# A change to a kernel

A Trainium2 kernel in raw Bass. Each change is traced through the code before it is run; then its result is given, and at the end why.

## The inputs

From the reference program:

~~~python
kernel_name = 'mk_conv_preact_d4_conv_nchw192_6d5073'
~~~

The reference program's inputs, by name, type and shape:

~~~text
x: float32 [2, 192, 96, 96]
L0_conv_w_reduce: float32 [180, 192]
L0_conv_b_reduce: float32 [180]
L0_conv_w_offset: float32 [360, 180]
L0_conv_b_offset: float32 [360]
L0_conv_w_dcnw: float32 [180, 180, 3, 3]
L0_conv_b_dcnw: float32 [180]
L0_conv_w_dcnh: float32 [180, 180, 3, 3]
L0_conv_b_dcnh: float32 [180]
L0_conv_w_expand: float32 [192, 180]
L0_conv_b_expand: float32 [192]
L0_conv_w_attn: float32 [2, 180]
L0_conv_b_attn: float32 [2]
L1_conv_merge_w: float32 [192, 192, 1, 1]
L1_conv_merge_b: float32 [192]
L2_conv_Wk: float32 [192, 192]
L2_conv_Wv: float32 [192, 192]
L2_conv_Wr: float32 [192, 192]
L2_conv_Wo: float32 [192, 192]
L2_conv_ln_g: float32 [192]
L2_conv_ln_b: float32 [192]
L2_conv_w_decay: float32 [192]
L2_conv_u: float32 [192]
L3_conv_W_in: float32 [768, 192]
L3_conv_conv_w: float32 [384, 1, 4]
L3_conv_conv_b: float32 [384]
L3_conv_W_x: float32 [44, 384]
L3_conv_W_dt: float32 [384, 12]
L3_conv_b_dt: float32 [384]
L3_conv_A_log: float32 [384, 16]
L3_conv_D: float32 [384]
L3_conv_W_out: float32 [192, 384]
~~~

## The kernel

This version passes the check below. Parts that the changes do not touch are left out, as marked.

~~~python
import numpy as np
import concourse.bass as bass
from concourse import mybir
from concourse.alu_op_type import AluOpType as ALU
from contextlib import ExitStack
F32 = mybir.dt.float32
I32 = mybir.dt.int32
ACT = mybir.ActivationFunctionType
AX = mybir.AxisListType
DS = bass.DynSlice
B, C, CM, H, W = 2, 192, 180, 96, 96
HW = H * W
NG, TAPS, CG = 10, 9, 18
NT = HW // 128
WIN = 8
# ... lines 16 to 23 left out
HM = CM // 2
class Phase:
# ... lines 26 to 36 left out
    def sb(self, shape, dt=F32):
        return self.ctx.enter_context(self.nc.sbuf_tensor(self._name("t"), shape, dt))
    def ps(self, shape):
        return self.ctx.enter_context(self.nc.psum_tensor(self._name("p"), shape, F32))
    def sem(self):
        return self.ctx.enter_context(self.nc.semaphore(self._name("s")))
    def sems(self, n):
        return [self.sem() for _ in range(n)]
    def tick(self, eng, sem):
        if self.cell is None:
            self.cell = self.sb([1, 16])
        self.turn = (self.turn + 1) % 16
        eng.memset(self.cell[:, self.turn:self.turn + 1], 0.0).then_inc(sem, 1)
# ... lines 50 to 57 left out
def group_norm_terms(nc, k, ST, nseg, GN):
    with Phase(nc, k.fresh("gn")) as p:
# ... lines 60 to 63 left out
        V = p.sb([HC, 4])
# ... lines 65 to 67 left out
        with p.block() as blk:
            @blk.vector
            def _(e):
# ... lines 71 to 80 left out
                e.tensor_tensor(Q[:, :], D[:, :], MV[:, :, 1], ALU.add).then_inc(s_q, 1)
                e.wait_ge(s_var, 1).then_inc(s_var, -1)
                e.tensor_scalar(V[:, :], PV[:, 0:4], EPS, None, ALU.add).then_inc(s_e, 1)
                e.wait_ge(s_sd, 1).then_inc(s_sd, -1)
                e.reciprocal(GN[:, :, 0], V[:, :]).then_inc(s_v, 1)
# ... lines 86 to 95 left out
            def _(e):
                e.wait_ge(s_e, 1).then_inc(s_e, -1)
                e.activation(V[:, :], V[:, :], ACT.Sqrt).then_inc(s_sd, 1)
def load_constants(nc, k):
    with Phase(nc, "cst") as p:
        s = p.sem()
        with p.block() as blk:
            @blk.sync
            def _(e):
                n = 0
                for dst, src in k.const_loads:
                    e.dma_start(dst, src).then_inc(s, 16)
                    n += 16
                e.wait_ge(s, n).then_inc(s, -n)
def first_norm_and_projections(nc, k):
# ... lines 111 to 113 left out
    with Phase(nc, "in") as p:
        X = p.sb([HC, 4, HW])
        ST = p.sb([HC, 4, 18, 6])
        GN = p.sb([HC, 4, 2])
# ... lines 118 to 135 left out
        BR = p.sb([HM, 2])
        BO = p.sb([HM, 4])
# ... lines 138 to 161 left out
        with p.block() as blk:
            @blk.sync
            def _(e):
                for dst, src in ((WR[:, :, :], k.d["w_reduceT"].rearrange("(k p) o -> p k o", p=HC)),
# ... lines 166 to 168 left out
                    e.dma_start(dst, src).then_inc(s_w, 16)
                e.wait_ge(s_w, 96).then_inc(s_w, -96)
                for s in s_wr:
                    e.sem_inc(s, 1)
                e.wait_ge(s_z, 1).then_inc(s_z, -1)
# ... lines 174 to 176 left out
                for c, (b, r) in enumerate(chunks):
# ... lines 178 to 182 left out
                    for conv in range(2):
                        e.dma_start(k.d["sxd"][b, 3 * r:3 * r + 3, conv].rearrange("i k x -> k i x"),
                                    SX[:, q, conv, :].rearrange("k (i x) -> k i x", i=3)).then_inc(s_sx[q], 16)
# ... lines 186 to 190 left out
            def _(e):
                def norm(c):
                    b, r = chunks[c]
                    for ch in range(2):
                        e.activation(XN[:, c % 2, ch, :], X[:, 2 * b + ch, r * NP:(r + 1) * NP], ACT.Identity,
                                     bias=GN[:, 2 * b + ch, 1:2], scale=GN[:, 2 * b + ch, 0:1]).then_inc(s_xn, 1)
                e.wait_ge(s_wr[0], 1).then_inc(s_wr[0], -1)
                norm(0)
                for c in range(N):
# ... lines 200 to 202 left out
                    for h in range(2):
                        e.activation(XR[:, c % 2, h, :], PB[:, h, 0:NP], ACT.Identity,
                                     bias=BR[:, h:h + 1]).then_inc(s_xr, 1)
                    e.wait_ge(s_cy, 1).then_inc(s_cy, -1)
                    for h in range(2):
                        e.activation(SY[:, c % 2, h, :], PC[:, 2 + h, 0:NP], ACT.Identity,
                                     bias=BO[:, 2 + h:3 + h]).then_inc(s_sy, 1)
            @blk.tensor
            def _(e):
# ... lines 212 to 218 left out
                def offsets(c, tiles, sem):
# ... lines 220 to 223 left out
                    ins.then_inc(sem, 1)
                def turn(src, sem):
                    e.wait_ge(s_pt, 1).then_inc(s_pt, -1)
                    for r in range(RC):
                        for h in range(2):
                            o = (r % 2) * CM + h * HM
                            ins = e.transpose(PT[:, r // 2, o:o + HM], src[:, h, r * W:(r + 1) * W],
                                              k.ident[0:HM, 0:HM])
                    ins.then_inc(sem, 1)
# ... lines 233 to 244 left out
                for i in range(2):
                    ins = e.transpose(PT[0:1, i, 0:W], MX[:, i:i + 1], k.ident[0:W, 0:W])
                ins.then_inc(s_mt, 1)
            @blk.vector
            def _(e):
                e.memset(Z[:, :, :], 0.0).then_inc(s_z, 1)
                for q in range(2):
                    e.sem_inc(s_st1[q], 16)
                    e.sem_inc(s_sx[q], 32)
                    e.sem_inc(s_st2[q], 16)
                e.sem_inc(s_pt, 1)
                e.wait_ge(s_wr[2], 1).then_inc(s_wr[2], -1)
                for i in range(2):
                    e.tensor_tensor(BO[:, i:i + 1], BO[:, i:i + 1], KX[:, :], ALU.add).then_inc(s_v, 1)
                e.wait_ge(s_v, 2).then_inc(s_v, -2)
                for c in range(N):
# ... lines 261 to 263 left out
                    e.tensor_copy(XT[:, q, :].rearrange("p (u v) -> p u v", u=2), PTv).then_inc(s_pt, 1)
                    e.wait_ge(s_sx[q], 32).then_inc(s_sx[q], -32)
                    e.wait_ge(s_cx, 1).then_inc(s_cx, -1)
                    for h in range(2):
                        ins = e.scalar_tensor_tensor(out=SX[:, q, h, :], in0=PC[:, h, 0:NP], scalar=BO[:, h:h + 1],
                                                     in1=PXR[:, :], op0=ALU.add, op1=ALU.add)
                    ins.then_inc(s_o1, 1)
                    e.wait_ge(s_st2[q], 16).then_inc(s_st2[q], -16)
                    e.wait_ge(s_ty, 1).then_inc(s_ty, -1)
                    e.tensor_reduce(MM[:, 0, c:c + 1], PTv, AX.XY, ALU.max)
                    e.tensor_reduce(MM[:, 1, c:c + 1], PTv, AX.XY, ALU.min)
                    e.tensor_copy(OY[:, q, :].rearrange("p (u v) -> p u v", u=2), PTv).then_inc(s_o2, 1)
                    p.tick(e, s_pt)
                e.wait_ge(s_pt, 1).then_inc(s_pt, -1)
                e.tensor_reduce(MX[:, 0:1], MM[:, 0, :], AX.X, ALU.max)
                e.tensor_reduce(MX[:, 1:2], MM[:, 1, :], AX.X, ALU.min).then_inc(s_m, 1)
                e.wait_ge(s_mt, 1).then_inc(s_mt, -1)
                e.tensor_reduce(FL[:, 0:1], PT[0:1, 0, 0:W], AX.X, ALU.max).then_inc(s_v, 1)
                e.tensor_reduce(FL[:, 1:2], PT[0:1, 1, 0:W], AX.X, ALU.min).then_inc(s_v, 1)
                e.wait_ge(s_v, 2).then_inc(s_v, -2)
                e.tensor_scalar(FL[:, 2:3], FL[:, 0:1], FAR, None, ALU.is_gt).then_inc(s_v, 1)
                e.tensor_scalar(FL[:, 3:4], FL[:, 1:2], -FAR, None, ALU.is_lt).then_inc(s_v, 1)
                e.wait_ge(s_v, 2).then_inc(s_v, -2)
                e.tensor_tensor(FL[:, 2:3], FL[:, 2:3], FL[:, 3:4], ALU.max).then_inc(s_v, 1)
                e.wait_ge(s_v, 1).then_inc(s_v, -1)
                for i, (m, a) in enumerate(((NWIN - 1.0, 1.0), (-1.0, 1.0), (2.0, 0.0), (float(NT * NWIN), 0.0))):
                    e.tensor_scalar(FL[:, 4 + i:5 + i], FL[:, 2:3], m, a, ALU.mult, ALU.add).then_inc(s_v, 1)
                e.wait_ge(s_v, 4).then_inc(s_v, -4)
                e.tensor_copy(k.FLAG[:, :], FL[:, 4:8]).then_inc(s_v, 1)
                e.wait_ge(s_v, 1).then_inc(s_v, -1)
                for q in range(2):
                    e.wait_ge(s_st1[q], 16).then_inc(s_st1[q], -16)
                    e.wait_ge(s_sx[q], 32).then_inc(s_sx[q], -32)
                    e.wait_ge(s_st2[q], 16).then_inc(s_st2[q], -16)
def sample_and_convolve(nc, k):
    NB = 2 * NG
# ... lines 300 to 306 stand in the diff
    pieces.append(range(LEN * (NG - 1) // 128, NCK))
    with Phase(nc, "dc") as p:
# ... lines 309 to 320 stand in the diff
        FT = p.sb([HM, 2, 4, 128])
        QX = p.sb([W, 1])
# ... lines 323 to 332 stand in the diff
            nw = e.value_load(k.FLAG[0:1, 0:1], min_val=1, max_val=NWIN)
            for b in range(B):
                for y2 in range(NT // NRB):
                    with e.Fori(0, nw) as w:
                        body(b, y2, w)
        with p.block() as blk:
            @blk.sync
            def _(e):
                e.dma_start(WD[:, :, :, :], k.d["w_dcn"]).then_inc(s_w, 16)
                e.dma_start(QX[:, :], k.d["c_qx"]).then_inc(s_w, 16)
# ... lines 343 to 349 stand in the diff
                def tile_load(i, b, first):
                    e.dma_start(XW[:, i % 2, :, :], k.d["xrT"][b, DS(first, WIN + 2)].rearrange("r p c -> p r c"))\
# ... lines 352 to 368 stand in the diff
                        first = e.snap(near * (y + ((y * 43) >> 7)) + w * WIN + s0)
# ... lines 370 to 444 stand in the diff
                def sample(m):
                    i, j, g = m // NB % 2, m % NB, m % NG
                    if j == 0:
                        e.wait_ge(s_xw[i], 16).then_inc(s_xw[i], -16)
                    e.wait_ge(s_hx, 1).then_inc(s_hx, -1)
# ... lines 450 to 456 stand in the diff
                def turn_sum(i, conv):
                    for h in range(2):
# ... lines 459 to 482 stand in the diff
                        for u, c in enumerate(pieces[g]):
                            o = min(128, NG * LEN - 128 * c)
                            ins = e.matmul(PF[:, conv * CM:(conv + 1) * CM], VT[0:o, n % 2, u, :],
                                           WD[0:o, c, conv, :], start=(c == 0), stop=(c == NCK - 1),
                                           skip_group_check=True)
# ... lines 488 to 515 stand in the diff
                e.sem_inc(s_hyf, 2)
                e.sem_inc(s_ff, 1)
# ... lines 518 to 537 stand in the diff
                        e.wait_ge(s_hy, 1).then_inc(s_hy, -1)
                    e.wait_ge(s_t, 1).then_inc(s_t, -1)
                    hy = HY[:, i, :, :].rearrange("p c r -> p (c r)")[:, j * 72:(j + 1) * 72]
                    e.tensor_tensor(
                        Zt[:, n % 4, :].rearrange("p (b m i) -> p b m i", b=3, i=CG),
                        PT[n % 2][:, :, 0:432].rearrange("p b (m i) -> p b m i", i=CG),
                        hy.rearrange("p (b m) -> p b m", b=3).unsqueeze(3).to_broadcast([128, 3, 24, CG]),
# ... lines 545 to 586 stand in the diff
def mix_and_expand(nc, k):
    RC = 4
    NP = RC * W
    NCH = H // RC
    N = B * NCH
    RF, RG, RO = 6, 3, 4
    with Phase(nc, "mx") as p:
        FB = p.sb([HM, RF, 3, 4, 128])
        XI = p.sb([HC, RF, 2, NP])
        XO = p.sb([HC, RO, 2, NP])
        G0 = p.sb([HM, RG, 2, NP])
        G1 = p.sb([HM, RG, 2, NP])
        WE = p.sb([HM, 2, C])
        BE = p.sb([HC, 2])
        BD = p.sb([HM, 4])
        WA = p.sb([HM, 2, 2])
        BA = p.sb([1, 2])
        ON = p.sb([1, HM])
        O1 = p.sb([128, 1])
        MN = p.sb([HM, B, 4])
        FA = p.sb([HM, B, 2])
        L = p.sb([1, B, 2])
        LM = p.sb([1, B])
        AT = p.sb([HM, B, 2])
        BB = p.sb([HM, B, 2])
        PL = p.ps([HM, 512])
        PE = [p.ps([HC, 2, 512]) for _ in range(3)]
        (s_w, s_o1, s_mean, s_v, s_fa, s_l, s_lx, s_ex, s_at, s_ab, s_bb, s_g0, s_g1, s_pe, s_xo, s_bn) = p.sems(16)
        s_fb = p.sems(RF)
        s_xi = p.sems(RF)
        s_st = p.sems(RO)
        with p.block() as blk:
            @blk.sync
            def _(e):
                for dst, src in ((WE[:, :, :], k.d["w_expT"].rearrange("(h p) o -> p h o", p=HM)), (BE[:, :], k.d["b_expT"]),
                                 (BD[:, :], k.d["b_dcnT"]), (WA[:, :, :], k.d["w_attnT"].rearrange("(h p) o -> p h o", p=HM)),
                                 (BA[:, :], k.d["b_attn"]), (ON[:, :], k.d["c_ones"][0:1, 0:HM])):
                    e.dma_start(dst, src).then_inc(s_w, 16)
                def load(c):
                    b, r, q = c // NCH, c % NCH, c % RF
                    r0 = 1 + b * NT + 3 * r
# ... lines 628 to 630 left out
                    e.dma_start(FB[:, q, :, :, :], k.d["fd"][r0:r0 + 3].rearrange("y c (h p) x -> p y (c h) x", p=HM))\
# ... lines 632 to 637 left out
            def _(e):
# ... lines 639 to 641 left out
                def store(c):
                    b, r, q = c // NCH, c % NCH, c % RO
                    e.wait_ge(s_bn, c + 1)
                    e.dma_start(k.d["x1"][b, :, :, r * NP:(r + 1) * NP].rearrange("h p n -> p h n"), XO[:, q, :, :])\
                        .then_inc(s_st[q], 16)
                for c in range(N):
# ... lines 648 to 651 left out
                    for h in range(2):
                        ins = e.activation(G0[:, q, h, :].rearrange("p (y x) -> p y x", x=128), FB[:, c % RF, :, h, :],
                                           ACT.Identity, bias=BB[:, b, h:h + 1], scale=AT[:, b, 1:2])
# ... lines 655 to 659 left out
                for q in range(RO):
                    e.wait_ge(s_st[q], 16 * (N // RO))
            @blk.tensor
            def _(e):
                e.wait_ge(s_o1, 1)
                for b in range(B):
# ... lines 666 to 669 left out
                e.wait_ge(s_w, 96)
                e.wait_ge(s_fa, 1)
                for b in range(B):
# ... lines 673 to 677 left out
                e.matmul(PL[:, 16:20], ON[:, :], L[:, :, :], start=True, stop=True).then_inc(s_ab, 1)
# ... lines 679 to 689 left out
            def _(e):
# ... lines 691 to 696 left out
                e.wait_ge(s_w, 96)
                e.wait_ge(s_mean, 1)
                chained(e.scalar_tensor_tensor(out=MN[:, :, :], in0=PL[:, 0:8].rearrange("p (b i) -> p b i", b=B),
                                               scalar=1.0 / HW, in1=BD[:, :].unsqueeze(1).to_broadcast([HM, B, 4]),
                                               op0=ALU.mult, op1=ALU.add))
                e.tensor_tensor(FA[:, :, :], MN[:, :, 0:2], MN[:, :, 2:4], ALU.add).then_inc(s_fa, 1)
                e.wait_ge(s_l, 1)
                chained(e.tensor_tensor(L[:, :, :], PL[0:1, 8:12].rearrange("p (b i) -> p b i", b=B),
                                        BA[:, :].unsqueeze(1).to_broadcast([1, B, 2]), ALU.add))
                chained(e.tensor_reduce(LM[:, :], L[:, :, :], AX.X, ALU.max))
                e.tensor_tensor(L[:, :, :], L[:, :, :], LM[:, :].unsqueeze(2).to_broadcast([1, B, 2]), ALU.subtract)\
                    .then_inc(s_lx, 1)
                e.wait_ge(s_ex, 1)
                chained(e.tensor_reduce(LM[:, :], L[:, :, :], AX.X, ALU.add))
# ... lines 711 to 713 left out
                e.wait_ge(s_ab, 1)
# ... lines 715 to 731 left out
                def expand(c):
# ... lines 733 to 735 left out
                    if c >= RO:
                        e.wait_ge(s_st[q], 16 * (c // RO))
                    for m in range(2):
                        e.scalar_tensor_tensor(out=XO[:, q, m, :], in0=PE[c % 3][:, m, 0:NP], scalar=BE[:, m:m + 1],
                                               in1=XI[:, c % RF, m, :], op0=ALU.add, op1=ALU.add).then_inc(s_xo, 1)
# ... lines 741 to 754 left out
        with p.block() as blk:
            @blk.sync
            def _(e):
# ... lines 758 to 763 left out
                for q in range(RO):
                    e.wait_ge(s_st[q], 16 * (N // RO)).then_inc(s_st[q], -16 * (N // RO))
def edges_and_merge(nc, k):
# ... lines 767 to 770 left out
    with Phase(nc, "ed") as p:
        GN = p.sb([HC, 4, 2])
# ... lines 773 to 782 left out
        s_w, s_v, s_z, s_xn, s_t, s_e, s_pe, s_xo, s_bf, s_tf, s_x1f = p.sems(11)
        s_wr = p.sems(2)
        s_x1 = p.sems(4)
        s_st = p.sems(2)
# ... lines 787 to 789 left out
        def at(r, dy, dx, h):
# ... lines 791 to 793 left out
        with p.block() as blk:
            @blk.sync
            def _(e):
                e.dma_start(WM[:, :, :], k.d["w_mergeT"].rearrange("(h p) o -> p h o", p=HC)).then_inc(s_w, 16)
                e.dma_start(BM[:, :], k.d["b_mergeT"]).then_inc(s_w, 16)
                e.wait_ge(s_w, 32).then_inc(s_w, -32)
                for s in s_wr:
                    e.sem_inc(s, 1)
                for b in range(B):
# ... lines 803 to 808 left out
                    for r in range(NCH):
# ... lines 810 to 812 left out
                        e.dma_start(k.d["x2"][b, :, :, r * NP:(r + 1) * NP].rearrange("h p n -> p h n"), XO[:, q, :, :])\
                            .then_inc(s_st[q], 16)
                for q in range(2):
                    e.wait_ge(s_st[q], 16).then_inc(s_st[q], -16)
            @blk.scalar
            def _(e):
                e.wait_ge(s_z, 1).then_inc(s_z, -1)
                for b in range(B):
                    if b:
                        e.wait_ge(s_bf, 1).then_inc(s_bf, -1)
                    for i in range(4):
                        e.wait_ge(s_x1[i], 16).then_inc(s_x1[i], -16)
                        for h in range(2):
                            e.activation(XPv[:, h, 1 + i * QR:1 + (i + 1) * QR, 1:1 + W],
                                         X1[:, h, i * QR * W:(i + 1) * QR * W].rearrange("p (y x) -> p y x", x=W),
                                         ACT.Identity, bias=GN[:, 2 * b + h, 1:2],
                                         scale=GN[:, 2 * b + h, 0:1]).then_inc(s_xn, 1)
            @blk.gpsimd
            def _(e):
                e.memset(XP[:, :, :], 0.0).then_inc(s_z, 1)
                for c, (b, r) in enumerate(chunks):
# ... lines 834 to 843 left out
                    ins.then_inc(s_t, 1)
# ... lines 845 to 856 left out
            def _(e):
                e.wait_ge(s_wr[1], 1).then_inc(s_wr[1], -1)
                def merge(c):
# ... lines 860 to 862 left out
                    if c >= 2:
                        e.wait_ge(s_st[q], 16).then_inc(s_st[q], -16)
                    for m in range(2):
                        e.scalar_tensor_tensor(out=XO[:, q, m, :], in0=PE[q][:, m, 0:NP], scalar=BM[:, m:m + 1],
                                               in1=X1[:, m, r * NP:(r + 1) * NP],
                                               op0=ALU.add, op1=ALU.add).then_inc(s_v, 1)
# ... lines 869 to 872 left out
                for c, (b, r) in enumerate(chunks):
                    q = c % 2
                    e.wait_ge(s_t, 1).then_inc(s_t, -1)
                    for h in range(2):
                        e.tensor_tensor(T1[:, q, h, :], T1[:, q, h, :], T2[:, q, h, :], ALU.add).then_inc(s_v, 1)
# ... lines 878 to 892 left out
def wkv(nc, k):
# ... lines 894 to 898 left out
    RKV, RX, RE, REV = 3, 2, 3, 4
    yf_v = k.d["yfd"].rearrange("b h p n -> b (h p) n")
    yb_v = k.d["ybd"].rearrange("b h p n -> b (h p) n")
    with Phase(nc, "wk") as p:
        GN = p.sb([HC, 4, 2])
# ... lines 904 to 919 left out
        PP = [p.ps([128, 2, T]) for _ in range(2)]
# ... lines 921 to 928 left out
        s_st = p.sems(REV)
        def mirror(n):
            return 2 * (NCH - 1 - n // 2) + n % 2
        with p.block() as blk:
            @blk.sync
            def _(e):
                e.wait_ge(s_z, 1)
                for h in range(2):
                    for i, src in ((0, k.d["w_kT"]), (1, k.d["w_vT"])):
                        rows = src[h * HC:(h + 1) * HC, :]
                        e.dma_start(W1[:, i, h, :], rows[:, 0:128]).then_inc(s_w, 16)
                        e.dma_start(W2[:, i, 0, h, 0:64], rows[:, 128:C]).then_inc(s_w, 16)
                        e.dma_start(W2[:, i, 1, h, 64:128], rows[:, 128:C]).then_inc(s_w, 16)
                e.dma_start(EW[:, :], k.d["w_decayT"]).then_inc(s_w, 16)
                e.dma_start(U[:, :], k.d["uT"]).then_inc(s_w, 16)
# ... lines 944 to 953 left out
                def load_kv(n):
# ... lines 955 to 957 left out
                    src = k.d["kvd"][m]
                    if n - RKV < NF:
                        e.wait_ge(s_ks[q], 16 * ((n - RKV) // RKV + 1))
                    e.dma_start(KV[:, q, 0:4:3, :], src[:, 2:6:3, :]).then_inc(s_kl[q], 16)
                    e.dma_start(KV[:, q, 2:6:3, :], src[:, 0:4:3, :]).then_inc(s_kl[q], 16)
                    e.dma_start(KV[0:64, q, 1:5:3, :], src[64:128, 1:5:3, :]).then_inc(s_kl[q], 16)
                    e.dma_start(KV[64:128, q, 1:5:3, :], src[0:64, 1:5:3, :]).then_inc(s_kl[q], 16)
                def store_y(n):
# ... lines 966 to 968 left out
                    for dst, src in ((yf_v[b, 0:128, t0:t0 + T], EV[:, q, 0, :]),
# ... lines 970 to 972 left out
                        e.dma_start(dst, src).then_inc(s_st[q], 16)
# ... lines 974 to 987 left out
            def _(e):
# ... lines 989 to 996 left out
                def norm(n):
# ... lines 998 to 1001 left out
                    for d in range(2):
                        for h in range(2):
                            x = XI[:, q, 2 * d + h, ::-1] if d else XI[:, q, 2 * d + h, :]
                            ins = e.activation(XN[:, q, 2 * d + h, :], x, ACT.Identity,
                                               bias=GN[:, 2 * b + h, 1:2], scale=GN[:, 2 * b + h, 0:1])
                    ins.then_inc(s_xn, 1)
                def unload(n, i):
                    q = n % RKV
                    if i == 0 and n >= RKV:
                        e.wait_ge(s_ev, n - RKV + 1)
                        e.wait_ge(s_ks[q], 16 * ((n - RKV) // RKV + 1))
                    e.wait_ge(s_mm, 3 * n + i + 1)
                    e.activation(KV[:, q, 2 * i:2 * i + 2, :], PP[(3 * n + i) % 2][:, :, :], ACT.Copy).then_inc(s_kv, 1)
# ... lines 1015 to 1062 left out
            def _(e):
                e.wait_ge(s_w, 16 * 14)
                for n in range(NF):
                    q = n % RX
                    e.wait_ge(s_xn, n + 1)
                    for t in range(6):
# ... lines 1069 to 1072 left out
                        dst = PP[g % 2][:, t % 2, :]
# ... lines 1074 to 1175 left out
def gate_and_project(nc, k):
# ... lines 1177 to 1180 left out
    with Phase(nc, "gp") as p:
        GN = p.sb([HC, 4, 2])
# ... lines 1183 to 1195 left out
        GB = p.sb([HC, 2, 2])
        AV = p.sb([HC, HC])
        EP = p.sb([HC, 1])
        PR = p.ps([HC, 2, T])
# ... lines 1200 to 1202 left out
        (s_w, s_xn, s_r, s_sg, s_s, s_h, s_m, s_d, s_sq, s_var, s_ln, s_rs, s_hn, s_af, s_po, s_xo, s_bn, s_ep) = p.sems(18)
        s_xi = p.sems(RX)
        s_yy = p.sems(RY)
        s_st = p.sems(R2)
        with p.block() as blk:
# ... lines 1208 to 1236 left out
            def _(e):
                def norm(n):
# ... lines 1239 to 1242 left out
                    for h in range(2):
                        ins = e.activation(XN[:, n % R2, h, :], XI[:, n % RX, h, :], ACT.Identity,
                                           bias=GN[:, 2 * b + h, 1:2], scale=GN[:, 2 * b + h, 0:1])
# ... lines 1246 to 1263 left out
                def affine(n):
                    e.wait_ge(s_hn, n + 1)
                    for h in range(2):
                        ins = e.activation(HN[:, n % 3, h, :], HN[:, n % 3, h, :], ACT.Identity,
                                           bias=GB[:, h, 1:2], scale=GB[:, h, 0:1])
# ... lines 1269 to 1328 left out
            def _(e):
# ... lines 1330 to 1341 left out
                def scale(n):
# ... lines 1343 to 1380 left out
DI = 2 * C
ND = DI // 128
RK = 12
NS = 16
def mamba_inputs(nc, k):
    T = 512
    NCH = HW // T
    with Phase(nc, "mi") as p:
        GN = p.sb([HC, 4, 2])
# ... lines 1390 to 1401 left out
        PP = p.sb([128, 2, ND, T])
# ... lines 1403 to 1423 left out
        with p.block() as blk:
# ... lines 1425 to 1456 left out
            def _(e):
# ... lines 1458 to 1462 left out
                def norm(n):
                    b = n // NCH
                    e.wait_ge(s_xi[n % 3], 16).then_inc(s_xi[n % 3], -16)
                    for h in range(2):
                        ins = e.activation(XN[:, n % 3, h, :], XI[:, n % 3, h, :], ACT.Identity,
                                           bias=GN[:, 2 * b + h, 1:2], scale=GN[:, 2 * b + h, 0:1])
# ... lines 1469 to 1549 left out
            def _(e):
# ... lines 1551 to 1558 left out
                def conv(n):
# ... lines 1560 to 1617 left out
def mamba_scan(nc, k):
# ... lines 1619 to 1625 left out
    with Phase(nc, "ms") as p:
# ... lines 1627 to 1630 left out
        BR = p.sb([NS, 2, T])
        UT = p.sb([128, 2, TB, WT])
# ... lines 1633 to 1654 left out
        s_st = p.sems(2)
        with p.block() as blk:
            @blk.sync
            def _(e):
# ... lines 1659 to 1674 left out
                def spread(i):
# ... lines 1676 to 1679 left out
                    src = k.d["bcd"][b, NS + n, t0:t0 + T]
# ... lines 1681 to 1701 left out
            def _(e):
# ... lines 1703 to 1705 left out
                def unload(c, tb):
                    e.wait_ge(s_pt, TB * c + tb + 1)
                    e.activation(UT[:, c % 2, tb, :], PO[:, tb % 2, 0:WT], ACT.Copy).then_inc(s_ev, 1)
# ... lines 1709 to 1716 left out
                for i in range(N):
# ... lines 1718 to 1728 left out
                    for tb in range(TB):
                        ins = e.activation(BU[:, i % RT, tb, :], UT[:, c % 2, tb, 0:DI], ACT.Copy,
                                           scale=UT[:, c % 2, tb, DI + n:DI + n + 1])
# ... lines 1732 to 1873 left out
def program(nc, ins, out, phases=PHASES, kind="Internal"):
# ... lines 1875 to 1953 left out
    ins = {n: nc.dram_tensor(n, a.shape, mybir.dt.from_np(a.dtype), kind="ExternalInput").ap()
           for n, a in arrays.items()}
# ... lines 1956 to 1959 left out
~~~

## The check

Each version is built for the chip and then run in the instruction-level simulator with its race detector on. The run must end, and the outputs must be finite and agree with the reference within bounds. A version can fail by a data race, a semaphore race, a deadlock, NaN or inf, wrong values, a read of memory that it has not written, or a refusal by the build. The simulator fills memory that was never written with NaN and refuses most reads of bytes that still belong to an earlier tile. The race detector takes semaphore waits and drains, with what follows from them, as order. Queue order serves between TensorE's matmuls and transposes, except in the row-tile case below; on another engine it does not order a compute instruction's write after an earlier compute instruction's read, whatever the distance. It also counts as data races, when nothing orders them, two engines on one PSUM bank and 32-partition quadrant, reads included; two matmuls from different row tiles of one tiling mode into one bank and quadrant; and two Pool instructions in which different Q7 cores both read or both write the same 16 partitions, the cores being counted from each operand's start partition. A wait on an engine's compute instruction covers its earlier compute instructions. Most reads of SBUF or PSUM bytes last written under another tensor's name are refused, padding included.

## Change 1, to the kernel above

~~~diff
--- before.py
+++ after.py
@@ -300,7 +300,8 @@
     NRB = 4
     NBB = NB * NRB
     NPX = TAPS * 128
-    NHX, AHEAD = 8, 6
+    RP, AHEAD, LEAD = 8, 12, 6
+    EXTRA = AHEAD // 2
     HALF = WIN // 2 * CG
     LEN = TAPS * CG
     pieces = [range(LEN * g // 128, LEN * (g + 1) // 128) for g in range(NG - 1)]
@@ -309,12 +310,12 @@
         WD = p.sb([128, NCK, 2, CM])
         XW = p.sb([W, 2, WIN + 2, CM])
         OYT = p.sb([128, 2, CM])
-        TAB = p.sb([128, 2, WIN + 1])
-        BX = p.sb([W, 5, 2, NPX])
-        HX = p.sb([W, NHX, NPX])
+        TAB = p.sb([128, NRB, WIN + 1])
+        HX = p.sb([W, RP, 2, NPX])
         HY = p.sb([128, 2, CM, WIN])
-        V = p.sb([128, 2, CM, WIN])
+        V = p.sb([128, CM, WIN])
         Zt = p.sb([128, 4, WIN * LEN])
+        ZQ = p.sb([128, 2, 2 * TAPS, 2 * CG])
         VA = p.sb([128, 2, NG * LEN])
         VT = p.sb([128, 2, 2, 128])
         ACC = p.sb([128, NRB, 2, CM])
@@ -323,10 +324,11 @@
         PT = [p.ps([128, 3, 512]) for _ in range(2)]
         PR = p.ps([128, 512])
         PF = p.ps([128, 512])
-        s_w, s_hy, s_ab, s_hx, s_t, s_z, s_va, s_tr, s_vt, s_bxf, s_f, s_ff, s_out, s_fin, s_rw, s_hyf, s_pt, s_va2, s_half, s_qt, s_sum = p.sems(21)
+        (s_w, s_hy, s_ab, s_hx, s_t, s_z, s_va, s_tr, s_vt, s_free, s_f, s_ff, s_out, s_fin, s_rw, s_hyf, s_pt, s_va2,
+         s_half, s_qt, s_sum) = p.sems(21)
         s_xw = p.sems(2)
         s_row = p.sems(2)
-        s_bx = p.sems(5)
+        s_bx = p.sems(RP)
         s_wr = p.sems(2)
         s_st = p.sems(2)
         def loops(e, body):
@@ -343,7 +345,7 @@
                 e.wait_ge(s_w, 32).then_inc(s_w, -32)
                 for s in s_wr:
                     e.sem_inc(s, 1)
-                e.sem_inc(s_bxf, 5)
+                e.sem_inc(s_free, RP)
                 near = e.value_load(k.FLAG[0:1, 1:2], min_val=0, max_val=1)
                 s0 = e.value_load(k.FLAG[0:1, 2:3], min_val=0, max_val=2)
                 t0 = e.value_load(k.FLAG[0:1, 3:4], min_val=0, max_val=NT * NWIN)
@@ -352,17 +354,13 @@
                         .then_inc(s_xw[i % 2], 16)
                 def row_loads(i, b, ti, y):
                     e.dma_start(OYT[:, i % 2, :], k.oyd_v[b, DS(y, 1)].rearrange("a p c -> (a p) c")).then_inc(s_row[i % 2], 16)
-                    e.dma_start(TAB[:, i % 2, :],
+                    e.dma_start(TAB[:, i, :],
                                 k.d["c_tab"][DS(ti, 1)].rearrange("a p c -> (a p) c")).then_inc(s_row[i % 2], 16)
-                def pair_load(j2, b, y, q):
+                def pair_load(slot, b, y, q):
+                    e.wait_ge(s_free, 1).then_inc(s_free, -1)
                     src = k.d["sxd"][b, DS(y, 1)].rearrange("a c (q k) x -> (a c q) (k x)", q=5)
                     src = src[q:q + 1, :].partition_broadcast(W)
-                    e.dma_start(BX[:, j2 % 5, :, :].rearrange("p u n -> p (u n)"), src)\
-                        .then_inc(s_bx[j2 % 5], 16)
-                def store_tile(i, at, sem):
-                    e.wait_ge(s_out, 2).then_inc(s_out, -2)
-                    dst = k.d["fd"][DS(at, 1)].rearrange("y c (h p) x -> p (c h) (y x)", p=HM)
-                    e.dma_start(dst, FT[:, i % 2, :, :]).then_inc(sem, 16)
+                    e.dma_start(HX[:, slot, :, :].rearrange("p u n -> p (u n)"), src).then_inc(s_bx[slot], 16)
                 def body(b, y2, w):
                     for i in range(NRB):
                         y = y2 * NRB + i
@@ -370,75 +368,59 @@
                         ti = e.snap(t0 + w + y * NWIN)
                         row_loads(i, b, ti, y)
                         for q in range(10):
-                            e.wait_ge(s_bxf, 1).then_inc(s_bxf, -1)
+                            pair_load((10 * i + q) % RP, b, y, q)
                             if q == 0:
                                 tile_load(i, b, first)
-                            pair_load(q, b, y, q)
-                            if q == 6:
-                                done = b * NT + y if i else e.snap(((w + 15) >> 4) * NRB + (b * NT + y))
-                                last = (i - 1) % NRB
-                                store_tile(last, done, s_st[last % 2])
                 loops(e, body)
                 row_loads(0, 0, 0, 0)
-                e.wait_ge(s_bxf, 1).then_inc(s_bxf, -1)
-                tile_load(0, 0, 0)
-                pair_load(0, 0, 0, 0)
-                e.wait_ge(s_bxf, 1).then_inc(s_bxf, -1)
-                pair_load(1, 0, 0, 1)
-                e.wait_ge(s_bxf, 1).then_inc(s_bxf, -1)
-                pair_load(2, 0, 0, 2)
-                store_tile(NRB - 1, B * NT, s_fin)
-                e.wait_ge(s_fin, 16).then_inc(s_fin, -16)
-                e.wait_ge(s_bxf, 2).then_inc(s_bxf, -2)
+                for q in range(EXTRA):
+                    pair_load(q, 0, 0, q)
+                    if q == 0:
+                        tile_load(0, 0, 0)
+                e.wait_ge(s_free, RP - 3).then_inc(s_free, 3 - RP)
             @blk.scalar
             def _(e):
                 e.wait_ge(s_wr[0], 1).then_inc(s_wr[0], -1)
-                def hats(j, slot):
-                    q, u = (j // 2) % 5, j % 2
+                def hats(m):
+                    q, u = m // 2 % RP, m % 2
                     if u == 0:
                         e.wait_ge(s_bx[q], 16).then_inc(s_bx[q], -16)
-                    e.activation(BX[:, q, u, :], BX[:, q, u, :], ACT.Abs, bias=QX[:, 0:1]).then_inc(s_ab, 1)
+                    e.activation(HX[:, q, u, :], HX[:, q, u, :], ACT.Abs, bias=QX[:, 0:1]).then_inc(s_ab, 1)
                     e.wait_ge(s_ab, 1).then_inc(s_ab, -1)
-                    e.activation(HX[:, slot, :], BX[:, q, u, :], ACT.Relu, bias=1.0, scale=-1.0)\
-                        .then_inc(s_hx, 1)
+                    e.activation(HX[:, q, u, :], HX[:, q, u, :], ACT.Relu, bias=1.0, scale=-1.0).then_inc(s_hx, 1)
                 def row_weights(i, step):
                     o = slice(step // 2 * HM, step // 2 * HM + HM)
                     if step % 2 == 0:
-                        e.wait_ge(s_rw, 1).then_inc(s_rw, -1)
+                        e.wait_ge(s_rw, 2).then_inc(s_rw, -2)
                     if step == 0:
                         e.wait_ge(s_hyf, 1).then_inc(s_hyf, -1)
                     if step % 2 == 0:
-                        e.activation(V[:, i, o, :], V[:, i, o, :], ACT.Abs).then_inc(s_va2, 1)
+                        e.activation(V[:, o, :], V[:, o, :], ACT.Abs).then_inc(s_va2, 1)
                     else:
                         e.wait_ge(s_va2, 1).then_inc(s_va2, -1)
-                        e.activation(HY[:, i, o, :], V[:, i, o, :], ACT.Relu, bias=1.0, scale=-1.0).then_inc(s_hy, 1)
+                        e.activation(HY[:, i, o, :], V[:, o, :], ACT.Relu, bias=1.0, scale=-1.0).then_inc(s_hy, 1)
                 for step in range(4):
                     row_weights(0, step)
-                for j in range(AHEAD):
-                    hats(j, j)
-                def keep_sum(i, conv):
-                    if conv == 0:
-                        e.wait_ge(s_st[i], 16).then_inc(s_st[i], -16)
-                    e.activation(FT[:, i, 2 * conv:2 * conv + 2, :].rearrange("p h x -> p (h x)"), PR[0:HM, 256:512],
-                                 ACT.Copy).then_inc(s_out, 1)
+                for m in range(AHEAD):
+                    hats(m)
+                def store_tile(i, at, sem):
+                    e.wait_ge(s_out, 2).then_inc(s_out, -2)
+                    dst = k.d["fd"][DS(at, 1)].rearrange("y c (h p) x -> p (c h) (y x)", p=HM)
+                    e.dma_start(dst, FT[:, i % 2, :, :]).then_inc(sem, 16)
                 def body(b, y2, w):
                     for n in range(NBB):
-                        e.wait_ge(s_tr, 1).then_inc(s_tr, -1)
-                        if n % NG == 1:
-                            keep_sum((n - 11) // NB % 2, n // NG % 2 ^ 1)
-                        for u, c in enumerate(pieces[n % NG]):
-                            o = min(128, NG * LEN - 128 * c)
-                            ins = e.activation(VT[0:o, n % 2, u, :], PR[0:o, u * 128:(u + 1) * 128], ACT.Copy)
-                        ins.then_inc(s_vt, 1)
-                        m = (n + AHEAD) % NBB
-                        hats(m % NB, m % NHX)
-                        if 14 <= n % NB < 18:
-                            row_weights((n // NB + 1) % 2, n % NB - 14)
+                        i, j = n // NB, n % NB
+                        if j == 3:
+                            y = y2 * NRB + i
+                            done = b * NT + y if i else e.snap(((w + 15) >> 4) * NRB + (b * NT + y))
+                            store_tile((i - 1) % NRB, done, s_st[(i - 1) % 2])
+                        hats((n + AHEAD) % NBB)
+                        if j in (4, 5, 9, 10):
+                            row_weights((i + 1) % 2, (4, 5, 9, 10).index(j))
                 loops(e, body)
-                e.wait_ge(s_tr, 1).then_inc(s_tr, -1)
-                keep_sum(1, 1)
+                store_tile(NRB - 1, B * NT, s_fin)
+                e.wait_ge(s_fin, 16).then_inc(s_fin, -16)
                 e.wait_ge(s_hyf, 1).then_inc(s_hyf, -1)
-                e.wait_ge(s_st[0], 16).then_inc(s_st[0], -16)
             @blk.tensor
             def _(e):
                 e.wait_ge(s_wr[1], 1).then_inc(s_wr[1], -1)
@@ -450,7 +432,7 @@
                     for t in range(TAPS):
                         ky = t // 3
                         ins = e.matmul(PT[j % 2][:, t // 3, (t % 3) * 144:(t % 3 + 1) * 144],
-                                       HX[:, m % NHX, t * 128:(t + 1) * 128],
+                                       HX[:, m // 2 % RP, m % 2, t * 128:(t + 1) * 128],
                                        XW[:, i, ky:ky + WIN, g * CG:(g + 1) * CG],
                                        start=True, stop=True)
                     ins.then_inc(s_t, 1)
@@ -459,24 +441,27 @@
                         ins = e.transpose(PR[0:HM, (2 + h) * 128:(3 + h) * 128], ACC[:, i, conv, h * HM:(h + 1) * HM],
                                           k.ident[:, :])
                     return ins
-                sample(0)
-                sample(1)
-                for j in range(2, 4):
+                for m in range(2):
+                    sample(m)
+                for m in range(2, LEAD):
                     e.wait_ge(s_pt, 1).then_inc(s_pt, -1)
-                    sample(j)
+                    if m % 2:
+                        e.sem_inc(s_free, 1)
+                    sample(m)
+                e.wait_ge(s_pt, 1).then_inc(s_pt, -1)
                 def body(b, y2, w):
                     for n in range(NBB):
-                        j, m = n % NB, (n + 4) % NBB
+                        j = n % NB
                         conv, g = j // NG, j % NG
                         e.wait_ge(s_va, 1).then_inc(s_va, -1)
                         for u, c in enumerate(pieces[g]):
                             o = min(128, NG * LEN - 128 * c)
                             ins = e.transpose(PR[0:o, u * 128:(u + 1) * 128],
                                               VA[:, n // NG % 2, 128 * c:128 * c + o], k.ident[:, :])
-                        if g == 1:
-                            ins = turn_sum((n - 11) // NB % NRB, conv ^ 1)
+                        if g == 2:
+                            ins = turn_sum((n - 12) // NB % NRB, conv ^ 1)
                         ins.then_inc(s_tr, 1)
-                        sample(m)
+                        sample((n + LEAD) % NBB)
                         e.wait_ge(s_vt, 1).then_inc(s_vt, -1)
                         if g == 0:
                             e.wait_ge(s_ff, 1).then_inc(s_ff, -1)
@@ -488,28 +473,32 @@
                         if g == NG - 1:
                             ins.then_inc(s_f, 1)
                         elif j % 2 == 0:
-                            ins.then_inc(s_bxf, 1)
+                            ins.then_inc(s_free, 1)
                 loops(e, body)
                 e.wait_ge(s_ff, 1).then_inc(s_ff, -1)
                 turn_sum(NRB - 1, 1).then_inc(s_tr, 1)
-                e.wait_ge(s_hx, 2).then_inc(s_hx, -2)
+                e.wait_ge(s_hx, AHEAD - LEAD).then_inc(s_hx, LEAD - AHEAD)
                 e.wait_ge(s_va, 2).then_inc(s_va, -2)
             @blk.gpsimd
             def _(e):
                 def halve(n):
                     z = Zt[:, n % 4, :].rearrange("p (t m) -> p t m", t=TAPS)
                     if n >= 2:
-                        e.wait_ge(s_sum, 1).then_inc(s_sum, -1)
-                        e.sem_inc(s_va, 1)
+                        if n % 2:
+                            e.wait_ge(s_sum, 1).then_inc(s_sum, -1)
+                            e.sem_inc(s_va, 2)
+                        else:
+                            e.wait_ge(s_qt, 1).then_inc(s_qt, -1)
                     e.wait_ge(s_z, 1).then_inc(s_z, -1)
                     e.tensor_tensor(z[:, :, 0:HALF], z[:, :, 0:HALF], z[:, :, HALF:2 * HALF], ALU.add)\
                         .then_inc(s_half, 1)
                 def body(b, y2, w):
                     for n in range(NBB):
-                        halve(n + 4)
-                for n in range(4):
+                        halve(n + 5)
+                for n in range(5):
                     halve(n)
                 loops(e, body)
+                e.wait_ge(s_z, 1).then_inc(s_z, -1)
             @blk.vector
             def _(e):
                 e.sem_inc(s_st[0], 16)
@@ -518,20 +507,33 @@
                 e.memset(ACC[:, :, :, :], 0.0)
                 e.memset(k.SUM[:, :, :, :], 0.0)
                 e.memset(FT[:, :, :, :], 0.0).then_inc(s_out, 1)
-                def rows(i, h):
-                    if h == 0:
-                        e.wait_ge(s_row[i], 32).then_inc(s_row[i], -32)
-                    o = slice(h * HM, h * HM + HM)
-                    e.tensor_tensor(V[:, i, o, :], OYT[:, i, o].unsqueeze(2).to_broadcast([128, HM, WIN]),
-                                    TAB[:, i, 0:WIN].unsqueeze(1).to_broadcast([128, HM, WIN]), ALU.add)\
+                def rows(i, s):
+                    if s == 0:
+                        e.wait_ge(s_row[i % 2], 32).then_inc(s_row[i % 2], -32)
+                    o = slice(s * (CM // 4), (s + 1) * (CM // 4))
+                    e.tensor_tensor(V[:, o, :], OYT[:, i % 2, o].unsqueeze(2).to_broadcast([128, CM // 4, WIN]),
+                                    TAB[:, i, 0:WIN].unsqueeze(1).to_broadcast([128, CM // 4, WIN]), ALU.add)\
                         .then_inc(s_rw, 1)
                 def add_up(b, i, conv):
                     e.wait_ge(s_f, 1).then_inc(s_f, -1)
                     total = k.SUM[:, b, conv, :]
                     e.tensor_tensor(total, total, PF[:, conv * CM:(conv + 1) * CM], ALU.add)
                     a = ACC[:, i, conv, :]
-                    e.scalar_tensor_tensor(out=a, in0=a, scalar=TAB[:, i % 2, WIN:WIN + 1],
+                    e.scalar_tensor_tensor(out=a, in0=a, scalar=TAB[:, i, WIN:WIN + 1],
                                            in1=PF[:, conv * CM:(conv + 1) * CM], op0=ALU.mult, op1=ALU.add).then_inc(s_ff, 1)
+                def keep_sum(i, conv):
+                    if conv == 0:
+                        e.wait_ge(s_st[i], 16).then_inc(s_st[i], -16)
+                    e.tensor_copy(FT[:, i, 2 * conv:2 * conv + 2, :].rearrange("p h x -> p (h x)"), PR[0:HM, 256:512])\
+                        .then_inc(s_out, 1)
+                def unload(n):
+                    e.wait_ge(s_tr, 1).then_inc(s_tr, -1)
+                    if n % NG == 2:
+                        keep_sum((n - 12) // NB % 2, n // NG % 2 ^ 1)
+                    for u, c in enumerate(pieces[n % NG]):
+                        o = min(128, NG * LEN - 128 * c)
+                        ins = e.tensor_copy(VT[0:o, n % 2, u, :], PR[0:o, u * 128:(u + 1) * 128])
+                    ins.then_inc(s_vt, 1)
                 def weigh(n):
                     i, j = n // NB % 2, n % NB
                     if j % NG == 0:
@@ -545,42 +547,50 @@
                         ALU.mult).then_inc(s_z, 1)
                     if j == NB - 1:
                         p.tick(e, s_hyf)
-                def rows_of(n):
-                    return Zt[:, n % 4, :].rearrange("p (t r i) -> p t r i", t=TAPS, r=WIN)
                 def quarter(n):
-                    e.wait_ge(s_half, 1).then_inc(s_half, -1)
-                    z = Zt[:, n % 4, :].rearrange("p (t m) -> p t m", t=TAPS)
-                    e.tensor_tensor(z[:, :, 0:2 * CG], z[:, :, 0:2 * CG], z[:, :, 2 * CG:4 * CG], ALU.add)\
-                        .then_inc(s_qt, 1)
+                    e.wait_ge(s_half, 2).then_inc(s_half, -2)
+                    z = Zt[:, n % 4:n % 4 + 2, :].rearrange("p s (t m) -> p (s t) m", t=TAPS)
+                    e.tensor_tensor(ZQ[:, n // 2 % 2, :, :], z[:, :, 0:2 * CG], z[:, :, 2 * CG:4 * CG], ALU.add)\
+                        .then_inc(s_qt, 2)
                 def sum_rows(n):
                     g = n % NG
                     e.wait_ge(s_qt, 1).then_inc(s_qt, -1)
-                    z = rows_of(n)
-                    e.tensor_tensor(VA[:, n // NG % 2, g * LEN:(g + 1) * LEN].rearrange("p (t i) -> p t i", t=TAPS),
-                                    z[:, :, 0, :], z[:, :, 1, :], ALU.add).then_inc(s_sum, 1)
+                    z = ZQ[:, n // 2 % 2, :, :]
+                    e.tensor_tensor(VA[:, n // NG % 2, g * LEN:(g + 2) * LEN].rearrange("p (t i) -> p t i", i=CG),
+                                    z[:, :, 0:CG], z[:, :, CG:2 * CG], ALU.add).then_inc(s_sum, 1)
                 def body(b, y2, w):
-                    for n in range(4, NBB + 4):
-                        weigh(n)
-                        quarter(n - 1)
-                        if n % NG == 3:
-                            add_up(b, (n - 13) // NB, (n - 13) // NG % 2)
-                        sum_rows(n - 2)
-                        if n % NB in (15, 16):
-                            rows((n // NB + 1) % 2, n % NB - 15)
-                for h in range(2):
-                    rows(0, h)
+                    for n in range(NBB):
+                        m = n + 5
+                        unload(n)
+                        if m % NB in (7, 9, 11, 13):
+                            rows((m // NB + 1) % NRB, (m % NB - 7) // 2)
+                        if m % 2 == 0:
+                            quarter(m - 2)
+                        else:
+                            sum_rows(m - 3)
+                        weigh(m + 1)
+                        if n % NG == NG - 1:
+                            add_up(b, n // NB, n // NG % 2)
+                for s in range(4):
+                    rows(0, s)
                 weigh(0)
                 p.tick(e, s_pt)
                 weigh(1)
                 p.tick(e, s_pt)
+                weigh(2)
+                p.tick(e, s_pt)
                 quarter(0)
-                weigh(2)
-                quarter(1)
+                weigh(3)
+                p.tick(e, s_pt)
                 sum_rows(0)
-                weigh(3)
+                weigh(4)
+                p.tick(e, s_pt)
                 quarter(2)
-                sum_rows(1)
+                weigh(5)
                 loops(e, body)
+                e.wait_ge(s_tr, 1).then_inc(s_tr, -1)
+                keep_sum(1, 1)
+                e.wait_ge(s_st[0], 16).then_inc(s_st[0], -16)
                 e.wait_ge(s_half, 1).then_inc(s_half, -1)
                 e.wait_ge(s_qt, 1).then_inc(s_qt, -1)
                 e.wait_ge(s_hy, 1).then_inc(s_hy, -1)
~~~

### Trace

1. Hunks in order.
- Constants: `RP, AHEAD, LEAD = 8, 12, 6`, `EXTRA = 6`.
- Buffers: TAB gets NRB=4 slots. BX goes, and HX becomes `[W, RP, 2, NPX]`. V becomes single. ZQ is new.
- Semaphores: `s_free` replaces `s_bxf`, and `s_bx` has 8.
- Sync: `sem_inc(s_free, RP)`; `pair_load` waits `s_free` and fills HX; `store_tile` leaves; the tail changes.
- Scalar: hats in place in HX; row_weights on single V; `store_tile` arrives; the PR evacuation leaves.
- Tensor: prologue to sample 5, with two sem_incs of `s_free`; `turn_sum` at g==2; `sample(n+6)`.
- Pool: halve five ahead, waiting `s_sum` on odd n and `s_qt` on even n.
- Vector: `rows` in quarters; `unload` and `keep_sum`; paired `quarter` and `sum_rows`; five `s_pt` ticks.

2. PT reuse. `sample(m)` writes PT[m%2], so weigh(m-2) must be over. The prologue waits `s_pt` before samples 2, 3, 4, 5 and once more, five in all. Vector ticks after weigh 0 to 4, also five. In the body, sample(n+6) needs weigh(n+4). Vector issues that in body n-2, before unload(n-1), and Tensor waited for unload(n-1) through `s_vt`. For n=0 the fifth tick covers it. No PT conflict follows.

3. Zt and ZQ. quarter(0) takes Zt slots 0,1 and quarter(2) slots 2,3; 1296 = 9*144, so `(s t)` merges. Is a Vector write after a Vector read ordered? weigh(m+1) at even m reuses slot (m-3)%4, read by quarter(m-4). sum_rows(m-4), at m-1, waited on that quarter's `s_qt`. At odd m the wait in sum_rows(m-3) comes just before weigh(m+1). For ZQ, quarter(n) waits for halve(n+1), which waited `s_sum` of sum_rows(n-2). Both orders hold.

4. `s_qt` has two consumers: Vector's sum_rows and Pool's even halve each wait 1 and take 1 of the 2 that quarter adds. Can leftovers meet a later wait? quarter(2) needs halve(3), hence halve(2)'s decrement, and sum_rows(0) precedes quarter(2) on Vector. halve(4) follows halve(3), which waited for sum_rows(0). So each pair of units is used up before the next two arrive. The two decrements are unordered, but the value is 2 or 1 at either wait and the wait is met both ways. Whether the detector objects to two consumers is not settled by the printed lines; it remains a possible semaphore race.

5. V and HY. rows for the next tile write V quarters at m%20 = 7, 9, 11, 13. V's first half was last read by Scalar step 1, which weigh(20i) waited for through `s_hy`. The second half was last read by step 3, awaited in weigh(20i+10), issued at m=20i+9, before m=20i+11. `s_rw` gives 4 per tile, and Scalar takes 2+2. HY is held by `s_hyf`: 2 initial plus T ticks, against 1+T+1 waits. Closed.

6. TAB, OYT and XW. Before the row load of tile t, Sync has passed pair 10t-1, so pair 10t-9 is free, by Tensor step 20t-22. add_up of tile t-4, at vector n=20t-61, is long past. XW of tile t-2 is last read by sample 20t-21. pair_load q=0 waited for the matmul of step 20t-20, which follows sample 20t-14. Both hold.

7. VA. At body n sum_rows(n+2) overwrites columns whose transposes ran about 20 steps earlier, and unload(n) has waited `s_tr` of step n. `s_va` totals N+2 (halve 3 to N+3, odd), against N in the body and 2 at the end. Other tails: `s_half` N+5 against N+4+1; `s_z` N+6 against N+5+1; `s_hx` N+12 against N+6+6; `s_qt` N+4 against (N/2+1)+(N/2+2)+1. All balance.

8. HX frees, with N = 20T steps. Sync starts `s_free` at 8. The Tensor prologue has `for m in range(2, LEAD)` with `if m % 2: e.sem_inc(s_free, 1)`: m=3 and m=5, so +2, for pairs 0 and 1. In the body `if g == NG - 1: ... s_f` and `elif j % 2 == 0: ... s_free`. g==9 is j=9 or 19, both odd, so every even j increments: 10 per tile, N/2 in all. At n=0 pair 2 is freed and at n=N-2 pair N/2+1, so N/2+2 pairs are freed.

9. Takes: `pair_load` waits and subtracts 1. The body makes 10 per tile, N/2, and the tail `for q in range(EXTRA)` makes 6. During the run there is no stall: pair p needs pair p-8, freed at step 2p-20, while Scalar needs it at its step 2p-12. The sum at the end is 8 + 2 + N/2 - N/2 - 6 = 4. The next line is `e.wait_ge(s_free, RP - 3).then_inc(s_free, 3 - RP)`, a wait for 5.

10. Does another line add the fifth unit? `s_free` is touched only in Sync's `sem_inc`, `pair_load`, Tensor's two prologue increments and the body matmul. After the loops Tensor waits `s_ff`, turns the last sum, and waits `s_hx` and `s_va`; it adds nothing to `s_free`. In the old version 5 - 3 = 2 matched its wait of 2. In slots: pairs loaded N/2+6, freed N/2+2, four held, four of eight free. The function's lines are all printed or in the hunks. Sync therefore waits for ever.

11. Remaining places. `store_tile` on Scalar at j==3 needs `s_out` 2: the initial memset gives 1 and keep_sum(1,1) at n=2 the second; unload(2) does not depend on Scalar's j=3 work, as hats up to 14 are issued already. Vector's PSUM-to-SBUF copies in `unload` and `keep_sum` are legal. PR is read after `s_tr`, and the next transposes follow `s_vt`; keep_sum is before the copies that signal it.

12. Ranking: the certain fault on every schedule is Sync's last wait for 5 on a semaphore that ends at 4. The two consumers of `s_qt` are a lesser possibility, since the counts there are safe. The forecast is a hang at the end of the sampling phase.

Verdict before the run: it deadlocks (chance of passing: 4 in 100).

### Result

The version deadlocked.

~~~text
DeadlockException: Deadlock detected!
simulate(): machine quiescent with 5 timeline(s) still parked — deadlock:
  The program has branches, so an instruction said to be still to come may never run.
  Core 0: SP is stuck at I-9382 (EventSemaphore, just after kernel.py:363): dc_s28 (Sem151) is 4 and must be >= 5. Everything found on this core that adds to it has run; PE I-65165 (Matmult, kernel.py:470) is the last in program order.
  Core 0: PL is stuck at I-96457 (EventSemaphore): barrier_Pool_Activation_PE_DVE_SP_gather (Sem96) is 3 and must be >= 4. SP I-96454 (Drain, just before kernel.py:634) would add 1, but comes 2 instructions after I-9382, where SP is stuck; 56 more instructions would add to it.
  Core 0: PE is stuck at I-96451 (EventSemaphore, just before kernel.py:677): barrier_Pool_Activation_PE_DVE_SP_release (Sem97) is 0 and must be >= 1. PL I-96458 (EventSemaphore) would add 4, but comes 1 instruction after I-96457, where PL is stuck; 14 more instructions would add to it.
  Core 0: ACT is stuck at I-96449 (EventSemaphore, just before kernel.py:650): barrier_Pool_Activation_PE_DVE_SP_release (Sem97) is 0 and must be >= 1. PL I-96458 (EventSemaphore) would add 4, but comes 1 instruction after I-96457, where PL is stuck; 14 more instructions would add to it.
  Core 0: DVE is stuck at I-96453 (EventSemaphore, just before kernel.py:706): barrier_Pool_Activation_PE_DVE_SP_release (Sem97) is 0 and must be >= 1. PL I-96458 (EventSemaphore) would add 4, but comes 1 instruction after I-96457, where PL is stuck; 14 more instructions would add to it.
~~~

## Trying a fix

Steps 8 and 9 found it: SP's wait `e.wait_ge(s_free, RP - 3).then_inc(s_free, 3 - RP)` needs 5, and the message has dc_s28 (Sem151) at 4 with every adder run. The wait can take 4, the units that remain.

~~~diff
--- before.py
+++ after.py
@@ -378,5 +378,5 @@
                     if q == 0:
                         tile_load(0, 0, 0)
-                e.wait_ge(s_free, RP - 3).then_inc(s_free, 3 - RP)
+                e.wait_ge(s_free, RP - 4).then_inc(s_free, 4 - RP)
             @blk.scalar
             def _(e):
~~~

Sync's last wait is met by the 4 units that remain, and its decrement leaves `s_free` at zero, so SP reaches the barrier where the other four engines already stand. No buffer or data order changes. The remaining risk is a fault the hang hid: a later comparison could show wrong values. The counts in the trace make that less likely than a pass. Chance of passing: 77 in 100.

The patched version passed the check.

The pass confirms the count: 4 units remain, and a wait for 4 lets Sync finish. It also shows that the hang hid no further fault this check sees; the patched version was not run on a chip. The patch cures the fault, adds no order and gives up nothing of the change. Its literal 4 holds only while `EXTRA` and the two prologue increments stay as they are.

## Why change 1 failed

The rule is the code's own arithmetic: a wait above everything that will ever be added, less what is taken, is never met. Before the change the last wait was for 2, which is what 5 initial units less 3 tail loads left. A chip would hang as well, since the Trainium skill's page on hangs names unsatisfiable semaphore waits as a usual cause; not run on one.

The trace in hindsight. Steps 8 to 10 decided it, and they hold. Step 4 left open whether two consumers of `s_qt`, Vector's `sum_rows` and Pool's `halve`, would be called a semaphore race. The patched version keeps those lines and passed, so the checker accepts them; a chip run is not shown. Step 7's other tail counts (`s_va`, `s_half`, `s_z`, `s_hx`, `s_qt`) recount to the same totals.

To carry over. When a change alters the depth of a ring, how far loads run ahead, or which steps release slots, add up every increment and take of the free-slot semaphore, prologue and tail included. Compare the remainder with the constant in the final draining wait.
